# A change to a kernel

A Trainium2 kernel in raw Bass. Each change is traced through the code before it is run; then its result is given, and at the end why.

## The inputs

From the reference program:

~~~python
kernel_name = 'mk_adaln_d2_jaxref_r8_de1c9b'
~~~

The reference program's inputs, by name, type and shape:

~~~text
L0_attn_x: float32 [2, 1024, 256]
L0_attn_w_qkv: float32 [256, 768]
L0_attn_w_out: float32 [256, 256]
L0_ffn_wq_gate: int32 [704, 256]
L0_ffn_s_gate: float32 [704]
L0_ffn_wq_up: int32 [704, 256]
L0_ffn_s_up: float32 [704]
L0_ffn_wq_down: int32 [256, 704]
L0_ffn_s_down: float32 [256]
L0_c: float32 [2, 256]
L0_wmod: float32 [256, 1536]
L1_attn_q_w: float32 [256, 256]
L1_attn_kv_w: float32 [128, 256]
L1_attn_c_w: float32 [256, 256]
L1_ffn_w_gate_up: float32 [2048, 256]
L1_ffn_w_proj: float32 [256, 1024]
L1_c: float32 [2, 256]
L1_wmod: float32 [256, 1536]
~~~

## The kernel

This version passes the check below. Parts that the changes do not touch are left out, as marked.

~~~python
import struct
from contextlib import ExitStack
import concourse.bass as bass
from concourse import mybir
F32 = mybir.dt.float32
BF16 = mybir.dt.bfloat16
I32 = mybir.dt.int32
ACT = mybir.ActivationFunctionType
ALU = mybir.AluOpType
AXIS_X = mybir.AxisListType.X
P = 128
B, T, D = 2, 1024, 256
TOK = B * T
NT = TOK // P
TILE = 512
NTILE = TOK // TILE
KT = TILE // P
CH = D // P
HEADS, DK = 16, 16
KV_HEADS = 4
GROUP = 4
# ... lines 22 to 29 left out
TERNARY_GROUP = 64
# ... lines 31 to 36 left out
M_ROW = TERMS * DK
KROWS = M_ROW + PARTS
SLOTS = 3
MASKED = -1e30
SA, CA, GA, SB, CB, GB = range(6)
def bf16_value(x):
    bits = struct.unpack("<I", struct.pack("<f", x))[0]
    bits = (bits + 0x7FFF + ((bits >> 16) & 1)) & 0xFFFF0000
    return struct.unpack("<f", struct.pack("<I", bits))[0]
class Own:
    def __init__(self, eng, sem):
        self.eng, self.sem, self.n = eng, sem, 0
    def step(self, ins):
        self.n += 1
        ins.then_inc(self.sem, 1)
        self.eng.wait_ge(self.sem, self.n)
def exp_steps():
    out, diagonals = [], 0
    for half in range(QH):
# ... lines 56 to 65 left out
    for half in range(QH):
# ... lines 67 to 75 left out
TASKS = max_tasks()
# ... lines 77 to 117 left out
def adaln_two_layers(nc, x, w_qkv, w_out, gateT, upT, downT, s_gate, s_up, s_down, cT0, wmod0,
                     q_wT, kv_wT, c_wT, guT, projT, cT1, wmod1, rope_cos, rope_sin, out):
    with ExitStack() as ctx:
        nc.disable_value_cache = True
        def sem(name):
            return ctx.enter_context(nc.semaphore(name))
        def sb(name, shape, dt=F32):
            return ctx.enter_context(nc.sbuf_tensor(name, shape, dt))
        def carve(arena, at, shape, dt):
            n = 1
            for s in shape:
                n *= s
            size = {F32: 4, I32: 4, BF16: 2}[dt]
            v = arena[:, at // 4:(at + n * size) // 4]
            if dt != F32:
                v = v.bitcast(dt)
            if len(shape) == 1:
                return v
            names = "abcd"[:len(shape)]
            pattern = f"p ({' '.join(names)}) -> p {' '.join(names)}"
            return v.rearrange(pattern, **{names[i]: shape[i] for i in range(1, len(shape))})
# ... lines 139 to 146 left out
        st = sb("st", [P, 2, KT, 6])
        rstd = sb("rstd", [P, NT])
        rs_t = sb("rs_t", [P, 2, NT])
        modc = sb("modc", [P, 2, 4, CH, B])
        gb = sb("gb", [P, 2, B, D])
        wo = sb("wo", [P, 2, B, CH, D])
        sgu = sb("sgu", [P, 2, C0])
        w0 = sb("w0", [P, CH, 3 * D])
# ... lines 155 to 162 stand in the diff
        shared = sb("shared", [P, 8192])
        accs = sb("accs", [P, QH, TILE])
        mraw = sb("mraw", [P, 2, GROUP, 2 * KT])
        negm = sb("negm", [P, QH, GROUP, KT])
        mrow = sb("mrow", [GROUP * KT, QH, 2, P])
        mpart = sb("mpart", [GROUP * KT, QH, PARTS, P], BF16)
        rc = sb("rc", [P, QH, KT, GROUP])
        qs = carve(qs_a, 0, [SLOTS, QH, GROUP, TILE], BF16)
        ks = carve(ks_a, 0, [SLOTS, GROUP, T], BF16)
        prob = carve(shared, 0, [RING, GROUP, TILE], F32)
        qf = carve(shared, 0, [4, TILE], F32)
# ... lines 174 to 188 stand in the diff
        wd0 = carve(qs_a, 12288, [B, C0, D], F32)
        sdb = carve(qs_a, 24576, [1, D], F32)
        gsd = carve(qs_a, 25600, [B, D], F32)
        g0 = carve(shared, 0, [2, C0, TILE], F32)
        sl = carve(shared, 24576, [2, TILE], F32)
        gp = [carve(arena, 0, [PARTS, C1, TILE], BF16) for arena in (shared, ks_a)]
        hh = carve(shared, 28672, [2, TILE], F32)
        hp = carve(qs_a, 0, [PARTS, 2, CH, TILE], BF16)
        hr = carve(qs_a, 12288, [CH, TILE], F32)
        gr = carve(qs_a, 16384, [2, TILE], F32)
        sq = carve(qs_a, 20480, [2, TILE], F32)
        ss = carve(qs_a, 24576, [2, TILE], F32)
        yt = carve(qs_a, 28672, [2, D], F32)
        rms = sb("rms", [P, 4, KT])
        ps = ctx.enter_context(nc.psum_tensor("ps", [P, 8, TILE], F32))
        qd = nc.dram_tensor("q_parts", [2, PARTS, D, TOK], BF16, kind="Internal").ap()
# ... lines 205 to 218 stand in the diff
            names = {}
            for n in ("p_xn p_tr p_hT q_mm q_ev q_free q_hi q_rest q_parts v_mm v_ev qr_sw qr_cos "
                      "ld mr0 mr1 mx_mm mx_red mc sx ex dg pv vb ac rcs "
                      "o_tr o_hT y_mm y_add f_xn f_tr f_hT hp_hi hp_rest hp_ready gu_mm sil gmul "
                      "g_hi g_rest g_parts sqs ssum d_mm d_add d_t w_conv").split():
                names[n] = sem(f"{n}_{L}")
# ... lines 225 to 233 stand in the diff
            def chunks(w):
# ... lines 235 to 257 stand in the diff
                    sp.dma_start(rope[:, 0, :], rope_cos).then_inc(rope_in, 16)
                    sp.dma_start(rope[:, 1, :], rope_sin).then_inc(rope_in, 16)
                def store_parts(n):
                    for u in range(QU[L]):
# ... lines 262 to 264 left out
                        sp.dma_start(dst[L, :, P * c:P * c + rows, TILE * n:TILE * (n + 1)]
# ... lines 266 to 292 left out
                store_parts(0)
                store_parts(1)
# ... lines 295 to 300 stand in the diff
                load(1, 1)
                barrier(sp, 1 + 4 * L)
# ... lines 303 to 307 left out
                with sp.Fori(0, UNITS - SLOTS) as i:
                    rows_out(i + 1, (i + 1) % SLOTS)
                    sp.wait_ge(s["pv"], NSTEP * (i + 1) + RING)
                    sp.wait_ge(s["ld"], LOADED * (i + SLOTS))
                    load(i + SLOTS, i % SLOTS)
                with sp.Fori(UNITS - SLOTS, UNITS - 1) as i:
# ... lines 314 to 319 stand in the diff
                    sp.dma_start(sdb[:, 0, :], s_down).then_inc(ffn_in, 16)
                barrier(sp, 3 + 4 * L)
                if L == 1:
                    for n in range(NTILE):
                        sp.wait_ge(s["d_add"], KT * (n + 1))
                        sp.dma_start(out.rearrange("b t d -> (b t) d")[TILE * n:TILE * (n + 1), :]
                                     .rearrange("(k p) d -> p k d", p=P),
                                     xres[:, KT * n:KT * (n + 1), :]).then_inc(stored, 16)
                    sp.wait_ge(stored, 16 * NTILE)
                barrier(sp, 4 + 4 * L)
# ... lines 330 to 342 stand in the diff
            for L in range(2):
                for b in range(B):
# ... lines 345 to 359 stand in the diff
                if n >= 1:
                    pe.wait_ge(s[ph + "_hT"], CH * n)
                for c in range(CH):
                    for k in range(KT):
                        mm = pe.transpose(ps[:, c, P * k:P * (k + 1)], src(n, k)[:, P * c:P * (c + 1)], ident[:, :])
                mm.then_inc(s[ph + "_tr"], 1)
            def project(L, n):
                s, w = S[L], (w0, w1)[L]
                pe.wait_ge(s["p_hT"], CH * (n + 1))
                for u in range(QU[L]):
# ... lines 370 to 372 left out
                    for k in range(CH):
                        mm = pe.matmul(ps[0:rows, 2 + u, :], w[:, k, P * u:P * u + rows], hT[:, n % 2, k, :],
                                       start=(k == 0), stop=(k == CH - 1))
                    mm.then_inc(s["q_mm"], 1)
                v_at, v_n = (2 * D, D) if L == 0 else (D + KV_HEADS * DK, KV_HEADS * DK)
                for j in range(2):
                    if n >= 1:
                        pe.wait_ge(s["v_ev"], 2 * (n - 1) + j + 1)
                    for t in range(2):
                        for k in range(CH):
                            mm = pe.matmul(ps[:, 6 + j, t * D:t * D + v_n],
                                           hT[:, n % 2, k, P * (2 * j + t):P * (2 * j + t + 1)],
                                           w[:, k, v_at:v_at + v_n], start=(k == 0), stop=(k == CH - 1))
                    mm.then_inc(s["v_mm"], 1)
            def use_bank(L, unit, slot, before, n, what):
# ... lines 388 to 391 left out
                if isinstance(what, int):
                    mm = max_task(L, unit, slot, TASKS[what], bank)
                else:
                    half = what[1]
                    pe.wait_ge(s["ac"], 2 * unit + half + 1)
                    for k in range(KT):
                        mm = pe.transpose(ps[:, bank, P * k:P * (k + 1)], accs[:, half, P * k:P * (k + 1)], ident[:, :])
                mm.then_inc(s["mx_mm"], 1)
            def max_task(L, unit, slot, what, bank):
# ... lines 401 to 408 left out
                at = half * TILE if kind == "tail" else 0
                for j, h in enumerate(heads):
                    mm = pe.matmul(ps[:, bank, n * j:n * (j + 1)], qs[0:M_ROW, slot, half, h, P * q:P * (q + 1)],
                                   ks[0:M_ROW, slot, 0 if L else h, at:at + n],
                                   start=(j == 0), stop=(kind == "full"), skip_group_check=True)
                if kind == "tail":
                    for j, h in enumerate(heads):
                        mm = pe.matmul(ps[:, bank, n * (j + 1) - P:n * (j + 1)], identb[:, :], causal[:, 0, :],
# ... lines 417 to 482 left out
            def gate_up(L, n, c):
# ... lines 484 to 493 left out
                for m in range(2):
                    for k in range(CH):
                        if L == 0:
                            mm = pe.matmul(ps[:, bank + m, :], gu0[:, k, m, P * c:P * (c + 1)], hT[:, n % 2, k, :],
                                           start=(k == 0), stop=(k == CH - 1))
                            continue
                        for part in range(PARTS):
                            mm = pe.matmul(ps[:, bank + m, :],
# ... lines 502 to 504 left out
                mm.then_inc(s["gu_mm"], 1)
            def sum_squares(n):
# ... lines 507 to 509 left out
                for t in range(KT):
                    mm = pe.matmul(ps[:, 2 + 2 * (i % 2), t:t + 1], ss[:, n % 2, P * t:P * (t + 1)], ones[:, :],
                                   start=True, stop=True)
                mm.then_inc(s["gu_mm"], 1)
            def down(L, n):
# ... lines 515 to 519 left out
                for j in range(2):
                    if n >= 1:
                        pe.wait_ge(s["d_add" if L == 0 else "d_t"], (2 if L == 0 else KT) * (n - 1) + (j + 1 if L == 0 else 2 * j + 2))
                    for t in range(2):
                        tok = slice(P * (2 * j + t), P * (2 * j + t + 1))
                        o = ps[:, 6 + j, t * D:(t + 1) * D]
                        if L == 0:
                            for c in range(C0):
                                mm = pe.matmul(o, g0[:, n % 2, c, tok], wd0[:, n // 2, c, :],
                                               start=(c == 0), stop=(c == C0 - 1))
                        else:
                            for c in range(C1):
                                for part in range(PARTS):
                                    mm = pe.matmul(o, gp[n % 2][:, part, c, tok], wp1[:, c, :],
                                                   start=(c == 0 and part == 0),
                                                   stop=(c == C1 - 1 and part == PARTS - 1))
# ... lines 536 to 541 stand in the diff
                        turn(s, "p", n + 1, lambda n, k: xn[:, n % 2, k, :])
                    project(L, n)
                barrier(pe, 1 + 4 * L)
# ... lines 545 to 548 left out
                with pe.Fori(0, LOOPS) as i:
                    for r in range(SLOTS):
                        attend(L, i * SLOTS + r + 1, (r + 1) % SLOTS)
                attend(L, UNITS - 1, (UNITS - 1) % SLOTS, last=True)
                barrier(pe, 2 + 4 * L)
                turn(s, "o", 0, lambda n, k: attn[:, KT * n + k, :])
                for n in range(NTILE):
# ... lines 556 to 561 stand in the diff
                turn(s, "f", 0, lambda n, k: xn[:, n % 2, k, :])
                for n in range(NTILE):
                    if L == 0 and n + 1 < NTILE:
# ... lines 565 to 575 left out
                down(L, NTILE - 1)
                barrier(pe, 4 + 4 * L)
        @block.scalar
# ... lines 579 to 591 stand in the diff
                if n >= 2:
                    if ph == "p":
                        act.wait_ge(s["v_mm"], 2 * (n - 1))
# ... lines 595 to 600 left out
                for c in range(CH):
                    if ph == "o":
                        act.activation(hT[:, n % 2, c, :], ps[:, c, :], ACT.Copy).then_inc(s["o_hT"], 1)
                    else:
                        act.activation(hT[:, n % 2, c, :], ps[:, c, :], ACT.Identity,
                                       bias=modc[:, L, base, c, n // 2:n // 2 + 1],
                                       scale=modc[:, L, base + 1, c, n // 2:n // 2 + 1]).then_inc(s[ph + "_hT"], 1)
            def pieces(L, n):
                s = S[L]
                v_n = (D, KV_HEADS * DK)[L]
                for u in range(QU[L]):
# ... lines 612 to 615 left out
                    act.activation(qf[0:rows, u, :], ps[0:rows, 2 + u, :], ACT.Copy,
                                   scale=(DK ** -0.5 if u < 2 else 1.0)).then_inc(s["q_ev"], 1)
# ... lines 618 to 637 left out
            def silus(L, n):
                s = S[L]
                for c in range([C0, C1][L]):
# ... lines 641 to 646 left out
                    if L == 0:
                        act.activation(sl[:, m % 2, :], ps[:, 2 + 2 * (i % 2), :], ACT.Silu,
                                       scale=sgu[:, 0, c:c + 1]).then_inc(s["sil"], 1)
                    else:
                        act.activation(sl[:, m % 2, :], ps[:, 2 + 2 * (i % 2), :], ACT.Silu).then_inc(s["sil"], 1)
# ... lines 652 to 663 left out
            for L in range(2):
# ... lines 665 to 670 left out
                barrier(act, 1 + 4 * L)
                exps(L, 0, first=True)
                with act.Fori(1, UNITS) as i:
                    exps(L, i)
                copy_out(s, UNITS - 1, 1)
# ... lines 676 to 681 stand in the diff
                    act.wait_ge(s_in, 32)
                for n in range(NTILE):
# ... lines 684 to 686 left out
                barrier(act, 4 + 4 * L)
        @block.vector
        def _(dve):
            own = Own(dve, dve_own)
# ... lines 691 to 696 left out
            def statistics(n):
                for k in range(KT):
                    ins = dve.bn_stats(st[:, 0, k, :], xres[:, KT * n + k, :])
                own.step(ins)
                for k in range(KT):
                    ins = dve.bn_aggr(mv[:, KT * n + k, :], st[:, 0, k, :])
                own.step(ins)
                r = slice(KT * n, KT * (n + 1))
                own.step(dve.tensor_scalar(rs_t[:, 0, r], mv[:, r, 1], LN_EPS, None, ALU.add))
                rsqrt(rs_t[:, 0, r], rstd[:, r], rs_t[:, 1, r])
            def normalise(s, ph, n):
                if n >= 2:
                    dve.wait_ge(s[ph + "_tr"], n - 1)
                for k in range(KT):
                    t = KT * n + k
                    ins = dve.tensor_scalar(xn[:, n % 2, k, :], xres[:, t, :], mv[:, t, 0:1], rstd[:, t:t + 1],
                                            ALU.subtract, ALU.mult)
                ins.then_inc(s[ph + "_xn"], 1)
            dve.wait_ge(cs_ready, 1)
# ... lines 716 to 770 stand in the diff
                for u in range(U):
                    rows = KV_HEADS * DK if L and u == 2 else P
# ... lines 773 to 775 left out
                    if L:
                        dve.wait_ge(rope_in, 32)
# ... lines 778 to 785 left out
                for u in range(U):
# ... lines 787 to 789 left out
                    dve.tensor_tensor(qp[0:rows, u, 2, :], qf[0:rows, u, :], qp[0:rows, u, 1, :],
                                      ALU.subtract).then_inc(s["q_parts"], 1)
            def max_task(L, unit, before, n, i):
# ... lines 793 to 795 left out
                if what[0] == "turn":
                    dve.tensor_copy(mrow[:, what[1], 0, :], ps[0:GROUP * KT, bank, 0:P]).then_inc(s["mx_red"], 1)
# ... lines 798 to 822 left out
            def row_part(s, unit, half, j):
# ... lines 824 to 835 left out
                else:
                    dve.wait_ge(s["mc"], before + 3)
                    dve.tensor_tensor(mpart[:, half, 2, :], rest, mpart[:, half, 1, :], ALU.subtract).then_inc(s["mc"], 1)
            def divide(L, unit, half, before, n):
# ... lines 840 to 845 left out
                dve.tensor_tensor(attn[:, bass.ds(b * 2 * KT + half * KT, KT), bass.ds(g * GROUP * DK, GROUP * DK)]
# ... lines 847 to 849 left out
                                  ALU.mult).then_inc(s["mx_red"], 1)
# ... lines 851 to 860 left out
            for L in range(2):
                s = S[L]
# ... lines 863 to 869 stand in the diff
                    max_task(L, 0, 0, i, i)
                attend(L, 0, first=True)
# ... lines 872 to 874 left out
                barrier(dve, 2 + 4 * L)
                for n in range(NTILE):
                    for j in range(2):
                        dve.wait_ge(s["y_mm"], 2 * n + j + 1)
                        r = xres[:, KT * n + 2 * j:KT * n + 2 * j + 2, :].rearrange("p t d -> p (t d)")
                        dve.tensor_tensor(r, ps[:, 2 + j, :], r, ALU.add).then_inc(s["y_add"], 1)
                    dve.wait_ge(s["y_add"], 2 * (n + 1))
                    statistics(n)
                if L == 0:
                    dve.wait_ge(s_in, 32)
                    dve.wait_ge(ffn_in, 64)
                    for b in range(B):
                        own.step(dve.tensor_tensor(gsd[:, b, :], sdb[:, 0, :], gb[:, 0, b, :], ALU.mult))
                    dve.tensor_scalar(gu0[:, :, :, :].rearrange("p k m n -> p (k m n)"),
                                      graw[:, :, :, :].rearrange("p k m n -> p (k m n)"),
                                      -128.0, None, ALU.add).then_inc(s["w_conv"], 1)
                    for b in range(B):
                        ins = dve.scalar_tensor_tensor(out=wd0[:, b, :, :], in0=draw[:, :, :], scalar=-128.0,
                                                       in1=gsd[:, b, :].unsqueeze(1).to_broadcast([P, C0, D]),
                                                       op0=ALU.add, op1=ALU.mult)
                    ins.then_inc(s["w_conv"], 1)
# ... lines 896 to 901 stand in the diff
                            r = xres[:, KT * n + 2 * j:KT * n + 2 * j + 2, :].rearrange("p t d -> p (t d)")
                            dve.tensor_tensor(r, ps[:, 6 + j, :], r, ALU.add).then_inc(s["d_add"], 1)
                        dve.wait_ge(s["d_add"], 2 * (n + 1))
                        statistics(n)
                    for n in range(NTILE):
                        if n + 1 < NTILE:
                            normalise(s, "f", n + 1)
                        for c in range(C0):
                            m_ = C0 * n + c
                            if c == 0 and n >= 2:
                                dve.wait_ge(s["d_mm"], 2 * (n - 1))
                            dve.wait_ge(s["sil"], m_ + 1)
# ... lines 914 to 919 stand in the diff
                else:
                    def hidden_parts(n):
# ... lines 922 to 925 left out
                    def hidden_low_parts(n):
                        dve.wait_ge(s["hp_rest"], n + 1)
                        own.step(dve.tensor_copy(hp[:, 1, n % 2], hr))
                        dve.tensor_tensor(hp[:, 2, n % 2], hr, hp[:, 1, n % 2], ALU.subtract).then_inc(s["hp_ready"], 1)
                    def low_parts(m):
# ... lines 931 to 933 left out
                        dve.tensor_tensor(g[:, 2, :], gr[:, m % 2, :], g[:, 1, :], ALU.subtract).then_inc(s["g_parts"], 1)
                    def root_mean_square(n):
                        i = gate_use(1, n, C1)
                        dve.wait_ge(s["gu_mm"], i + 1)
                        dve.tensor_scalar(rms[:, 0, :], ps[:, 2 + 2 * (i % 2), 0:KT],
                                          1.0 / HID1, RMS_EPS, ALU.mult, ALU.add).then_inc(s["gmul"], 1)
                        dve.wait_ge(s["gmul"], i + 1)
                        rsqrt(rms[:, 0, :], rms[:, 1, :], rms[:, 2, :])
                    def scale_out(n):
                        for t in range(KT):
# ... lines 944 to 946 left out
                            dve.scalar_tensor_tensor(out=yt[:, t % 2, :], in0=ps[:, 6 + t // 2, D * (t % 2):D * (t % 2 + 1)],
                                                     scalar=rms[:, 1, t:t + 1], in1=gb[:, 1, n // 2, :],
                                                     op0=ALU.mult, op1=ALU.mult).then_inc(s["d_t"], 1)
                    hidden_parts(0)
                    hidden_low_parts(0)
                    for n in range(NTILE):
                        if n + 1 < NTILE:
                            normalise(s, "f", n + 1)
                        for c in range(C1):
                            m_, i = C1 * n + c, gate_use(1, n, c)
# ... lines 957 to 965 left out
                            dve.tensor_copy(gp[n % 2][:, 0, c, :], hh[:, m_ % 2, :]).then_inc(s["g_hi"], 1)
# ... lines 967 to 979 left out
                barrier(dve, 4 + 4 * L)
        @block.gpsimd
        def _(pool):
            own = Own(pool, pool_own)
# ... lines 984 to 986 left out
            for v, x_ in ((ident[:, :], 0.0), (identb[:, :], 0.0), (causal[:, :, :], 0.0), (gones[:, :], 0.0),
                          (ones[:, :], 1.0), (vbuf[:, :, :, :], 1.0)):
                ins = pool.memset(v, x_)
            own.step(ins)
            own.step(pool.memset(gones[0:TERNARY_GROUP, 0:TERNARY_GROUP], 1.0))
            own.step(pool.memset(gones[TERNARY_GROUP:P, TERNARY_GROUP:P], 1.0))
            for m in (ident, identb):
                pool.affine_select(out=m[:, :], in_=m[:, :], compare_op=ALU.not_equal, fill=1.0, base=0,
# ... lines 995 to 1008 stand in the diff
                pool.tensor_copy(vbuf[:, KT * part:KT * (part + 1), 0:n, 0:DK],
                                 vall[:, bass.ds(b * 2 * KT + KT * part, KT), bass.ds(g * n * DK, n * DK)]
                                 .rearrange("p k (h e) -> p k h e", e=DK)).then_inc(S[L]["vb"], 1)
            def attend(L, unit, first=False, last=False):
                s = S[L]
                for k in range(NSTEP):
                    if STEPS[k][3]:
                        for pair in range(2):
# ... lines 1017 to 1019 left out
                            pool.affine_select(out=v, in_=v, compare_op=ALU.is_ge, fill=0.0, base=0,
# ... lines 1021 to 1023 left out
                        copy_values(L, unit, 1)
                    if k == NSTEP - PV_LAG and not last:
                        pool.wait_ge(s["pv"], NSTEP * unit + 2 * KT + RING)
# ... lines 1027 to 1034 stand in the diff
                for n in range(NTILE):
                    if L:
                        if n == 0:
                            pool.wait_ge(rope_in, 32)
                        else:
                            pool.wait_ge(s["q_rest"], U * n)
                        for u in range(U):
# ... lines 1042 to 1045 left out
                            pool.tensor_tensor(x_, x_, rope[0:rows, 0, TILE * (n % 2):TILE * (n % 2 + 1)],
                                               ALU.mult).then_inc(s["qr_cos"], 1)
                        pool.wait_ge(s["qr_cos"], U * (n + 1))
                    for u in range(U):
                        rows = KV_HEADS * DK if L and u == 2 else P
                        pool.wait_ge(s["q_hi"], U * n + u + 1)
# ... lines 1052 to 1057 stand in the diff
                attend(L, 0, first=True)
                with pool.Fori(1, UNITS - 1) as i:
                    attend(L, i)
# ... lines 1061 to 1066 stand in the diff
                        if n:
                            pool.wait_ge(s["hp_ready"], n)
                        pool.tensor_tensor(hr, hT[:, n % 2], hp[:, 0, n % 2], ALU.subtract).then_inc(s["hp_rest"], 1)
                    def add_out(n):
                        for t in range(KT):
                            pool.wait_ge(s["d_t"], KT * n + t + 1)
                            r = xres[:, KT * n + t, :]
                            pool.tensor_tensor(r, r, yt[:, t % 2, :], ALU.add).then_inc(s["d_add"], 1)
                    rest_of_input(0)
                    for n in range(NTILE):
                        for c in range(C1):
                            m_ = C1 * n + c
                            pool.wait_ge(s["g_hi"], m_ + 1)
                            if m_ >= 2:
                                pool.wait_ge(s["g_parts"], m_ - 1)
                            pool.tensor_tensor(gr[:, m_ % 2, :], hh[:, m_ % 2, :], gp[n % 2][:, 0, c, :],
                                               ALU.subtract).then_inc(s["g_rest"], 1)
                            if c == 3 and n + 1 < NTILE:
                                rest_of_input(n + 1)
                            pool.wait_ge(s["sqs"], m_ + 1)
                            if c == 0:
                                if n >= 2:
                                    pool.wait_ge(s["gu_mm"], gate_use(1, n - 2, C1) + 1)
                                pool.tensor_copy(ss[:, n % 2, :], sq[:, m_ % 2, :]).then_inc(s["ssum"], 1)
                            else:
                                pool.wait_ge(s["ssum"], m_)
                                pool.tensor_tensor(ss[:, n % 2, :], ss[:, n % 2, :], sq[:, m_ % 2, :],
                                                   ALU.add).then_inc(s["ssum"], 1)
# ... lines 1095 to 1099 left out
def _arrays(i):
# ... lines 1101 to 1108 left out
    sign = np.where(np.arange(P) % 2, 1, -1).astype(np.float32)[:, None]
    arrays = dict(
# ... lines 1111 to 1114 left out
        q_wT=a["L1_attn_q_w"].T, kv_wT=a["L1_attn_kv_w"].T, c_wT=a["L1_attn_c_w"].T,
        guT=a["L1_ffn_w_gate_up"].T, projT=a["L1_ffn_w_proj"].T, cT1=a["L1_c"].T, wmod1=a["L1_wmod"],
# ... lines 1117 to 1130 left out
~~~

## The check

Each version is built for the chip and then run in the instruction-level simulator with its race detector on. The run must end, and the outputs must be finite and agree with the reference within bounds. A version can fail by a data race, a semaphore race, a deadlock, NaN or inf, wrong values, a read of memory that it has not written, or a refusal by the build. The simulator fills memory that was never written with NaN and refuses most reads of bytes that still belong to an earlier tile.

## Change 1, to the kernel above

~~~diff
--- before.py
+++ after.py
@@ -155,8 +155,10 @@
         w1 = sb("w1", [P, CH, D + 2 * KV_HEADS * DK])
         gu1 = sb("gu1", [P, CH, 2 * HID1], BF16)
         wp1 = sb("wp1", [P, C1, D], BF16)
-        attn = sb("attn", [P, NT, D])
-        vall = sb("vall", [P, NT, D])
+        attn_a = sb("attn_a", [P, NT * D])
+        vall_a = sb("vall_a", [P, NT * D])
+        attn = carve(attn_a, 0, [NT, D], F32)
+        vall = carve(vall_a, 0, [NT, D], F32)
         vbuf = sb("vbuf", [P, 2 * KT, GROUP, 2 * DK])
         qs_a = sb("qs_a", [P, 8192])
         ks_a = sb("ks_a", [P, 8192])
@@ -174,15 +176,18 @@
         qp = carve(shared, 8192, [4, PARTS, TILE], BF16)
         swapped = carve(shared, 20480, [2, TILE], F32)
         rope = carve(shared, 24576, [2, T], F32)
-        wm = carve(ks_a, 0, [2, CH, 6 * D], F32)
-        gones = sb("gones", [P, P], BF16)
+        wm = [carve(attn_a, 0, [CH, 6 * D], F32), carve(shared, 20480, [CH, 6 * D], F32)]
         ct = sb("ct", [P, 2, CH, B])
         cs = sb("cs", [P, 2, CH, B])
-        csb = carve(ks_a, 24576, [2, CH, B, P], F32)
-        ga = carve(ks_a, 28672, [2 * B, D], F32)
-        gtmp = carve(shared, 0, [2, D], F32)
-        raw1 = carve(qs_a, 0, [12, TILE], F32)
-        tern = carve(shared, 4096, [8, TILE], BF16)
+        csb = carve(attn_a, 12288, [2, CH, B, P], F32)
+        graw_mod = carve(qs_a, 0, [2 * B, 2, D], F32)
+        gtmp = carve(qs_a, 8192, [2, 2 * D], F32)
+        ga = carve(ks_a, 24576, [2 * B, D], F32)
+        gones = sb("gones", [P, P], BF16)
+        raw1 = carve(ks_a, 0, [12, TILE], F32)
+        tsc = carve(vall_a, 0, [12, TILE], BF16)
+        tabs = carve(vall_a, 12288, [2, TILE], BF16)
+        above = carve(vall_a, 12288, [2, 2, TILE], BF16)
         graw = carve(shared, 0, [CH, 2, HP0], I32)
         draw = carve(shared, 12288, [C0, D], I32)
         gu0 = carve(qs_a, 0, [CH, 2, HP0], F32)
@@ -205,14 +210,16 @@
         kd = nc.dram_tensor("k_parts", [2, PARTS, D, TOK], BF16, kind="Internal").ap()
         phase_end = sem("phase_end")
         tick = sem("tick")
-        x_in, c_in, s_in, w_in, raw_in, ffn_in, rope_in = (sem(n) for n in (
-            "x_in", "c_in", "s_in", "w_in", "raw_in", "ffn_in", "rope_in"))
+        c_in, s_in, w0_in, w1_in, wo_in, raw_in, ffn_in, rope_in = (sem(n) for n in (
+            "c_in", "s_in", "w0_in", "w1_in", "wo_in", "raw_in", "ffn_in", "rope_in"))
+        x_in = [sem(f"x_in{n}") for n in range(NTILE)]
+        wm_in = [sem(f"wm_in{L}") for L in range(2)]
         dve_own, act_own, pool_own = sem("dve_own"), sem("act_own"), sem("pool_own")
         consts = sem("consts")
-        cs_ready, csb_ready, mod_mm, gate_mm, gates_ready, wo_ready = (sem(n) for n in (
-            "cs_ready", "csb_ready", "mod_mm", "gate_mm", "gates_ready", "wo_ready"))
-        t_cast, t_abs, t_sign, t_sum, t_scale, t_done = (sem(n) for n in (
-            "t_cast", "t_abs", "t_sign", "t_sum", "t_scale", "t_done"))
+        cs_ready, csb_ready, mod_mm, mod_ready, gate_mm, gate_out, gates_ready = (sem(n) for n in (
+            "cs_ready", "csb_ready", "mod_mm", "mod_ready", "gate_mm", "gate_out", "gates_ready"))
+        t_cast, t_abs, t_sum, t_scale, t_above, t_done = (sem(n) for n in (
+            "t_cast", "t_abs", "t_sum", "t_scale", "t_above", "t_done"))
         stored = sem("stored")
         S = []
         for L in range(2):
@@ -225,9 +232,12 @@
             names["q_out"] = [sem(f"q_out{u}_{L}") for u in range(4)]
             S.append(names)
         QU = [4, 3]
+        def tern_chunk(i):
+            return gu1[:, i // 4, TILE * (i % 4):TILE * (i % 4 + 1)] if i < 8 else \
+                wp1[:, 2 * (i - 8):2 * (i - 7), :].rearrange("p c n -> p (c n)")
         def barrier(eng, k):
             eng.drain().then_inc(phase_end, 1)
-            eng.wait_ge(phase_end, 5 * (k + 1))
+            eng.wait_ge(phase_end, 5 * k)
         block = ctx.enter_context(nc.Block())
         @block.sync
         def _(sp):
@@ -235,23 +245,23 @@
                 return w.rearrange("(k p) n -> p k n", p=P)
             sp.dma_start(ct[:, 0], chunks(cT0)).then_inc(c_in, 16)
             sp.dma_start(ct[:, 1], chunks(cT1)).then_inc(c_in, 16)
-            sp.dma_start(wm[:, 0], chunks(wmod0)).then_inc(w_in, 16)
-            sp.dma_start(wm[:, 1], chunks(wmod1)).then_inc(w_in, 16)
-            for n in range(NTILE):
+            def load_x(n):
                 sp.dma_start(xres[:, KT * n:KT * (n + 1), :],
                              x.rearrange("b t d -> (b t) d")[TILE * n:TILE * (n + 1), :]
-                             .rearrange("(k p) d -> p k d", p=P)).then_inc(x_in, 16)
-            sp.dma_start(w0[:, :, :], chunks(w_qkv)).then_inc(w_in, 16)
-            sp.dma_start(w1[:, :, 0:D], chunks(q_wT)).then_inc(w_in, 16)
-            sp.dma_start(w1[:, :, D:], chunks(kv_wT)).then_inc(w_in, 16)
+                             .rearrange("(k p) d -> p k d", p=P)).then_inc(x_in[n], 16)
+            load_x(0)
+            sp.dma_start(wm[0], chunks(wmod0)).then_inc(wm_in[0], 16)
+            sp.dma_start(wm[1], chunks(wmod1)).then_inc(wm_in[1], 16)
+            sp.dma_start(w0[:, :, :], chunks(w_qkv)).then_inc(w0_in, 16)
+            for n in range(1, NTILE):
+                load_x(n)
             for L, w in enumerate((w_out, c_wT)):
                 for b in range(B):
-                    sp.dma_start(wo[:, L, b], chunks(w)).then_inc(w_in, 16)
+                    sp.dma_start(wo[:, L, b], chunks(w)).then_inc(wo_in, 16)
+            sp.dma_start(w1[:, :, 0:D], chunks(q_wT)).then_inc(w1_in, 16)
+            sp.dma_start(w1[:, :, D:], chunks(kv_wT)).then_inc(w1_in, 16)
             sp.dma_start(sgu[:, 0, :], s_gate).then_inc(s_in, 16)
             sp.dma_start(sgu[:, 1, :], s_up).then_inc(s_in, 16)
-            sp.dma_start(raw1[:, 0:8, :].rearrange("p (k c) n -> p k (c n)", k=CH), chunks(guT)).then_inc(raw_in, 16)
-            sp.dma_start(raw1[:, 8:12, :].rearrange("p c (a n) -> p (c a) n", a=2), chunks(projT)).then_inc(raw_in, 16)
-            barrier(sp, 0)
             for L in range(2):
                 s = S[L]
                 if L:
@@ -295,6 +305,8 @@
                 for u in range(QU[L]):
                     sp.wait_ge(s["q_out"][u], 16 * QH)
                 store_parts(2)
+                if L == 0:
+                    sp.wait_ge(gates_ready, 1)
                 load(0, 0)
                 store_parts(3)
                 sp.wait_ge(s["ld"], LOADED)
@@ -314,6 +326,8 @@
                     rows_out(i + 1, (i + 1) % SLOTS)
                 barrier(sp, 2 + 4 * L)
                 if L == 0:
+                    sp.dma_start(raw1[:, 0:8, :].rearrange("p (k c) n -> p k (c n)", k=CH), chunks(guT)).then_inc(raw_in, 16)
+                    sp.dma_start(raw1[:, 8:12, :].rearrange("p c (a n) -> p (c a) n", a=2), chunks(projT)).then_inc(raw_in, 16)
                     for i, w in enumerate((gateT, upT)):
                         sp.dma_start(graw[:, :, i, :], chunks(w)).then_inc(ffn_in, 16)
                     sp.dma_start(draw, chunks(downT)).then_inc(ffn_in, 16)
@@ -330,13 +344,13 @@
         @block.tensor
         def _(pe):
             pe.wait_ge(cs_ready, 1)
-            pe.wait_ge(w_in, 16 * 9)
             for L in range(2):
+                pe.wait_ge(wm_in[L], 16)
                 for i, m in enumerate((SA, CA, SB, CB)):
                     for c in range(CH):
                         at = ((L * 4 + i) * CH + c) * B
                         for k in range(CH):
-                            mm = pe.matmul(ps[:, 0, at:at + B], wm[:, L, k, m * D + c * P:m * D + (c + 1) * P],
+                            mm = pe.matmul(ps[:, 0, at:at + B], wm[L][:, k, m * D + c * P:m * D + (c + 1) * P],
                                            cs[:, L, k, :], start=(k == 0), stop=(k == CH - 1))
             mm.then_inc(mod_mm, 1)
             pe.wait_ge(csb_ready, 1)
@@ -345,15 +359,19 @@
                     for i, m in enumerate((GA, GB)):
                         for k in range(CH):
                             mm = pe.matmul(ps[:, 1 + 2 * L + b, i * D:(i + 1) * D], csb[:, L, k, b, :],
-                                           wm[:, L, k, m * D:(m + 1) * D], start=(k == 0), stop=(k == CH - 1))
+                                           wm[L][:, k, m * D:(m + 1) * D], start=(k == 0), stop=(k == CH - 1))
             mm.then_inc(gate_mm, 1)
             pe.wait_ge(consts, 1)
-            for i in range(12):
-                pe.wait_ge(t_abs, i + 1)
-                if i >= 2:
-                    pe.wait_ge(t_scale, i - 1)
-                pe.matmul(ps[:, 5 + i % 2, :], gones[:, :], tern[:, i % 2, :], start=True, stop=True).then_inc(t_sum, 1)
-            barrier(pe, 0)
+            pe.wait_ge(mod_ready, 1)
+            pe.wait_ge(gate_out, 2 * B)
+            pe.wait_ge(w0_in, 16)
+            def group_sums():
+                for i in range(12):
+                    pe.wait_ge(t_abs, i + 1)
+                    if i >= 2:
+                        pe.wait_ge(t_scale, i - 1)
+                    pe.matmul(ps[:, 4 + i % 2, :], gones[:, :], tabs[:, i % 2, :],
+                              start=True, stop=True).then_inc(t_sum, 1)
             def turn(s, ph, n, src):
                 if ph != "o":
                     pe.wait_ge(s[ph + "_xn"], n + 1)
@@ -536,6 +554,8 @@
                     mm.then_inc(s["d_mm"], 1)
             for L in range(2):
                 s = S[L]
+                if L:
+                    pe.wait_ge(w1_in, 32)
                 turn(s, "p", 0, lambda n, k: xn[:, n % 2, k, :])
                 for n in range(NTILE):
                     if n + 1 < NTILE:
@@ -556,6 +576,8 @@
                     if n + 1 < NTILE:
                         turn(s, "o", n + 1, lambda n, k: attn[:, KT * n + k, :])
                     out_project(L, n)
+                if L == 0:
+                    group_sums()
                 barrier(pe, 3 + 4 * L)
                 if L == 0:
                     pe.wait_ge(s["w_conv"], 2)
@@ -579,13 +601,25 @@
         def _(act):
             act.wait_ge(c_in, 32)
             act.activation(cs[:, :, :, :], ct[:, :, :, :], ACT.Silu).then_inc(cs_ready, 1)
-            for i in range(12):
-                act.wait_ge(t_cast, i + 1)
-                if i >= 2:
-                    act.wait_ge(t_done, i - 1)
-                act.activation(tern[:, i % 2, :], tern[:, 4 + i % 2, :], ACT.Abs).then_inc(t_abs, 1)
-                act.activation(tern[:, 2 + i % 2, :], tern[:, 4 + i % 2, :], ACT.Sign).then_inc(t_sign, 1)
-            barrier(act, 0)
+            act.wait_ge(gate_mm, 1)
+            for i in range(2 * B):
+                act.activation(graw_mod[:, i].rearrange("p g d -> p (g d)"), ps[:, 1 + i, :],
+                               ACT.Copy).then_inc(gate_out, 1)
+            act.wait_ge(mod_ready, 1)
+            def ternary_scales():
+                act.wait_ge(raw_in, 32)
+                for i in range(12):
+                    if i >= 2:
+                        act.wait_ge(t_sum, i - 1)
+                    act.activation(tabs[:, i % 2, :], raw1[:, i, :], ACT.Abs).then_inc(t_abs, 1)
+                    act.activation(tern_chunk(i), raw1[:, i, :], ACT.Copy).then_inc(t_cast, 1)
+                    if i >= 1:
+                        scale(i - 1)
+                scale(11)
+            def scale(i):
+                act.wait_ge(t_sum, i + 1)
+                act.activation(tsc[:, i, :], ps[:, 4 + i % 2, :], ACT.Copy,
+                               scale=1.0 / TERNARY_GROUP).then_inc(t_scale, 1)
             def features(L, ph, n, base):
                 s = S[L]
                 act.wait_ge(s[ph + "_tr"], n + 1)
@@ -676,6 +710,8 @@
                 barrier(act, 2 + 4 * L)
                 for n in range(NTILE):
                     features(L, "o", n, 0)
+                if L == 0:
+                    ternary_scales()
                 barrier(act, 3 + 4 * L)
                 features(L, "f", 0, 2)
                 if L == 0:
@@ -716,55 +752,25 @@
             dve.tensor_copy(csb[:, :, :, :, :].rearrange("p l k b q -> p (l k b) q"),
                             cs[:, :, :, :].rearrange("p l k b -> p (l k b)").unsqueeze(2)
                             .to_broadcast([P, 2 * CH * B, P])).then_inc(csb_ready, 1)
-            dve.wait_ge(x_in, 16 * NTILE)
-            for n in range(NTILE):
-                statistics(n)
+            dve.wait_ge(x_in[0], 16)
+            statistics(0)
             dve.wait_ge(mod_mm, 1)
             own.step(dve.tensor_copy(modc[:, :, :, :, :].rearrange("p l m c b -> p (l m c b)"),
                                      ps[:, 0, 0:2 * 4 * CH * B]))
             for L in range(2):
                 for i in (1, 3):
                     m = modc[:, L, i].rearrange("p c b -> p (c b)")
-                    ins = dve.tensor_scalar(m, m, 1.0, None, ALU.add)
-            own.step(ins)
-            dve.wait_ge(gate_mm, 1)
-            for L in range(2):
-                for b in range(B):
-                    for i in range(2):
-                        g = ps[:, 1 + 2 * L + b, i * D:(i + 1) * D]
-                        to = ga[:, 2 * L + b, :] if i == 0 else gb[:, L, b, :]
-                        own.step(dve.tensor_scalar(gtmp[:, 0, :], g, 0.0, 2.0, ALU.is_ge, ALU.mult))
-                        own.step(dve.tensor_scalar(gtmp[:, 0, :], gtmp[:, 0, :], -1.0, None, ALU.add))
-                        own.step(dve.tensor_tensor(gtmp[:, 1, :], g, gtmp[:, 0, :], ALU.mult))
-                        own.step(dve.scalar_tensor_tensor(out=to, in0=gtmp[:, 1, :], scalar=0.25, in1=gtmp[:, 0, :],
-                                                          op0=ALU.max, op1=ALU.mult))
-            dve.tensor_copy(gtmp[:, 0, 0:2], gtmp[:, 1, 0:2]).then_inc(gates_ready, 1)
-            dve.wait_ge(raw_in, 32)
-            def cast(i):
-                if i >= 2:
-                    dve.wait_ge(t_sign, i - 1)
-                dve.tensor_copy(tern[:, 4 + i % 2, :], raw1[:, i, :]).then_inc(t_cast, 1)
-            cast(0)
-            for i in range(12):
-                if i + 1 < 12:
-                    cast(i + 1)
-                a, sign, wb = tern[:, i % 2, :], tern[:, 2 + i % 2, :], tern[:, 4 + i % 2, :]
-                scale, m = tern[:, 6, :], tern[:, 7, :]
-                to = gu1[:, i // 4, TILE * (i % 4):TILE * (i % 4 + 1)] if i < 8 else \
-                    wp1[:, 2 * (i - 8):2 * (i - 7), :].rearrange("p c n -> p (c n)")
-                dve.wait_ge(t_sum, i + 1)
-                dve.tensor_scalar(scale, ps[:, 5 + i % 2, :], 1.0 / TERNARY_GROUP, bf16_value(1e-8),
-                                  ALU.mult, ALU.max).then_inc(t_scale, 1)
-                dve.wait_ge(t_scale, i + 1)
-                own.step(dve.scalar_tensor_tensor(out=m, in0=scale, scalar=0.5 + 2.0 ** -9, in1=a,
-                                                  op0=ALU.mult, op1=ALU.is_lt))
-                own.step(dve.tensor_tensor(m, m, scale, ALU.mult))
-                dve.wait_ge(t_sign, i + 1)
-                own.step(dve.tensor_tensor(m, m, sign, ALU.mult))
-                own.step(dve.tensor_tensor(m, m, wb, ALU.subtract))
-                dve.tensor_tensor(to, m, wb, ALU.add).then_inc(t_done, 1)
-                dve.wait_ge(t_done, i + 1)
-            barrier(dve, 0)
+                    own.step(dve.tensor_scalar(m, m, 1.0, None, ALU.add))
+            dve.drain().then_inc(mod_ready, 1)
+            def floor_gates(i):
+                g = graw_mod[:, i].rearrange("p g d -> p (g d)")
+                own.step(dve.tensor_scalar(gtmp[:, 0, :], g, 0.0, 2.0, ALU.is_ge, ALU.mult))
+                own.step(dve.tensor_scalar(gtmp[:, 0, :], gtmp[:, 0, :], -1.0, None, ALU.add))
+                own.step(dve.tensor_tensor(gtmp[:, 1, :], g, gtmp[:, 0, :], ALU.mult))
+                for h, to in enumerate((ga[:, i, :], gb[:, i // B, i % B, :])):
+                    r = slice(h * D, (h + 1) * D)
+                    own.step(dve.scalar_tensor_tensor(out=to, in0=gtmp[:, 1, r], scalar=0.25, in1=gtmp[:, 0, r],
+                                                      op0=ALU.max, op1=ALU.mult))
             def split(L, n):
                 s = S[L]
                 U = QU[L]
@@ -863,7 +869,18 @@
                 normalise(s, "p", 0)
                 for n in range(NTILE):
                     if n + 1 < NTILE:
+                        if L == 0:
+                            dve.wait_ge(x_in[n + 1], 16)
+                            statistics(n + 1)
                         normalise(s, "p", n + 1)
+                    if L == 0:
+                        if n == 0:
+                            dve.wait_ge(gate_out, 2 * B)
+                        if n < 2:
+                            for i in range(2 * n, 2 * n + 2):
+                                floor_gates(i)
+                        if n == 1:
+                            dve.tensor_copy(gtmp[:, 0, 0:2], gtmp[:, 1, 0:2]).then_inc(gates_ready, 1)
                     split(L, n)
                 barrier(dve, 1 + 4 * L)
                 for i in range(NTASK):
@@ -896,6 +913,16 @@
                 barrier(dve, 3 + 4 * L)
                 normalise(s, "f", 0)
                 if L == 0:
+                    def ternary_limits(i):
+                        scale, w = tsc[:, i, :], tern_chunk(i)
+                        half = 0.5 + 2.0 ** -9
+                        if i >= 2:
+                            dve.wait_ge(t_done, i - 1)
+                        own.step(dve.tensor_scalar(scale, scale, bf16_value(1e-8), None, ALU.max))
+                        dve.scalar_tensor_tensor(out=above[:, i % 2, 0], in0=scale, scalar=half, in1=w,
+                                                 op0=ALU.mult, op1=ALU.is_lt)
+                        dve.scalar_tensor_tensor(out=above[:, i % 2, 1], in0=scale, scalar=-half, in1=w,
+                                                 op0=ALU.mult, op1=ALU.is_gt).then_inc(t_above, 1)
                     def add_down(n):
                         for j in range(2):
                             dve.wait_ge(s["d_mm"], 2 * n + j + 1)
@@ -914,6 +941,8 @@
                             dve.scalar_tensor_tensor(out=g0[:, n % 2, c, :], in0=ps[:, 3 + 2 * (m_ % 2), :],
                                                      scalar=sgu[:, 1, c:c + 1], in1=sl[:, m_ % 2, :],
                                                      op0=ALU.mult, op1=ALU.mult).then_inc(s["gmul"], 1)
+                            if m_ % 2 == 0 and m_ // 2 < 12:
+                                ternary_limits(m_ // 2)
                             if c == DOWN_AT + 1 and n >= 1:
                                 add_down(n - 1)
                     add_down(NTILE - 1)
@@ -995,14 +1024,19 @@
                                    pattern=[[-1, P]], channel_multiplier=1)
             pool.affine_select(out=causal[:, :, :], in_=causal[:, :, :], compare_op=ALU.is_ge, fill=MASKED, base=0,
                                pattern=[[0, GROUP], [-1, P]], channel_multiplier=1).then_inc(consts, 1)
-            pool.wait_ge(w_in, 16 * 9)
-            pool.wait_ge(gates_ready, 1)
-            for L in range(2):
-                for b in range(B):
-                    ins = pool.tensor_tensor(wo[:, L, b], wo[:, L, b],
-                                             ga[:, 2 * L + b, :].unsqueeze(1).to_broadcast([P, CH, D]), ALU.mult)
-            own.step(ins)
-            barrier(pool, 0)
+            def gate_weights():
+                pool.wait_ge(wo_in, 16 * 4)
+                pool.wait_ge(gates_ready, 1)
+                for i in range(2 * B):
+                    pool.tensor_tensor(wo[:, i // B, i % B], wo[:, i // B, i % B],
+                                       ga[:, i, :].unsqueeze(1).to_broadcast([P, CH, D]), ALU.mult)
+            def ternary(i):
+                scale, w, over, under = tsc[:, i, :], tern_chunk(i), above[:, i % 2, 0], above[:, i % 2, 1]
+                pool.wait_ge(t_above, i + 1)
+                own.step(pool.tensor_tensor(over, over, under, ALU.subtract))
+                own.step(pool.tensor_tensor(over, over, scale, ALU.mult))
+                own.step(pool.tensor_tensor(over, over, w, ALU.subtract))
+                pool.tensor_tensor(w, over, w, ALU.add).then_inc(t_done, 1)
             def copy_values(L, unit, part):
                 b, g = unit // GROUPS, unit % GROUPS
                 n = GROUP if L == 0 else 1
@@ -1027,8 +1061,8 @@
                         copy_values(L, unit + 1, 0)
             for L in range(2):
                 s, U = S[L], QU[L]
-                if L == 0:
-                    own.step(pool.memset(ks_a[96:P, :].bitcast(BF16), 1.0))
+                pool.wait_ge(consts, 1)
+                own.step(pool.memset(ks_a[96:P, 0:SLOTS * GROUP * T // 2].bitcast(BF16), 1.0))
                 def part_of_pool(u, ready, n):
                     if U * n + u and (L and u != 1):
                         pool.wait_ge(s[ready], U * n + u)
@@ -1052,6 +1086,8 @@
                         part_of_pool(u, "q_rest", n)
                         pool.tensor_tensor(qf[0:rows, u, :], qf[0:rows, u, :], qp[0:rows, u, 0, :],
                                            ALU.subtract).then_inc(s["q_rest"], 1)
+                if L == 0:
+                    gate_weights()
                 barrier(pool, 1 + 4 * L)
                 copy_values(L, 0, 0)
                 copy_values(L, 0, 1)
@@ -1061,6 +1097,9 @@
                 attend(L, UNITS - 1, last=True)
                 barrier(pool, 2 + 4 * L)
                 barrier(pool, 3 + 4 * L)
+                if L == 0:
+                    for i in range(12):
+                        ternary(i)
                 if L == 1:
                     def rest_of_input(n):
                         pool.wait_ge(s["hp_hi"], n + 1)
~~~

### Trace

1. Hunks in order.
- attn and vall become carved arenas attn_a and vall_a.
- wm splits into attn_a and shared. csb goes to attn_a, graw_mod and gtmp to qs_a, ga and raw1 to ks_a, and tsc, tabs and above to vall_a.
- Semaphores are split: x_in[n], wm_in[L], w0_in, w1_in, wo_in, mod_ready, gate_out, t_above. wo_ready and t_sign go.
- tern_chunk is added, barrier 0 is removed, and barrier k waits for 5*k.
- SP reorders its loads, waits for gates_ready before load(0,0), and loads raw1 after barrier 2.
- PE takes per-load waits and moves the ternary sums to group_sums on banks 4 and 5.
- ACT copies the gates out of banks 1 to 4 and runs ternary_scales.
- DVE interleaves statistics, floor_gates and ternary_limits.
- Pool gains gate_weights, ternary and a memset in each layer.

2. Arena bytes.
- attn_a and vall_a hold 16*256*4 = 16384 bytes, as before.
- wm[0] is 2*1536*4 = 12288, so 0..12288. csb is 2*2*2*128*4 = 4096, so it ends at 16384.
- wm[1] is shared 20480..32768, the end of the arena. qf is 0..8192 and qp is 8192+4*3*512*2 = 20480, so neither meets wm[1]. swapped and rope do overlap it, but they belong to layer 1.
- graw_mod is qs_a 0..8192 and gtmp is 8192..12288.
- raw1 is ks_a 0..24576 and ga is 24576..28672. ks ends at 3*4*1024*2 = 24576.
- tsc is vall_a 0..12288, tabs 12288..14336, above 12288..16384.
The SBUF total is unchanged.

3. Barrier count: is 5*k right without barrier 0? Each engine now meets 1, 2, 3, 4 and then 5 to 8, so after the first one phase_end is 5 = 5*1, and after the last 40 = 5*8. All five engines show the pattern.

4. Among what was used behind barrier 0: constants, modc, wo, w0, w1 and xres.
- PE has `pe.wait_ge(consts, 1)`. That increment sits on the last Pool affine_select; each core finishes its earlier shares first, so ident is complete.
- modc is read by ACT after `act.wait_ge(mod_ready, 1)`. DVE raises it from a drain, after each update has had its own wait.
- w0 has w0_in at 16, and w1 has w1_in at 32 for two DMAs. wo has 16*4 for four DMAs, waited in gate_weights before Pool's drain at barrier 1; PE reads wo after barrier 2.
- xres is waited per tile: x_in[0] before statistics(0), then `x_in[n + 1]` before statistics(n+1).
- sgu keeps its s_in waits of 32 on ACT and DVE.

5. statistics(n+1) is now followed directly by normalise(n+1), which reads rstd. The Trainium skill's VectorE page says a same-engine read-after-write needs a semaphore, because the drain between operations does not make it safe. mv is awaited by `own.step(ins)`. The last write of rstd lies in rsqrt, whose body is left out, so its final wait cannot be read here. That is residual risk, not a printed fault.

6. PSUM at the start. Mod products fill bank 0 and gates fill banks 1 to 4. DVE reads bank 0 after mod_mm, and ACT reads banks 1..4 after gate_mm, with four gate_out increments. PE's first transpose targets banks 0 and 1 and project takes 2..7, after `pe.wait_ge(mod_ready, 1)` and `pe.wait_ge(gate_out, 2 * B)`, that is 4. While DVE reads bank 0, PE writes only 1..4. No bank is shared by two engines.

7. Could this start deadlock? DVE needs x_in[0] and mod_mm, then gives mod_ready. ACT needs gate_mm, gives gate_out, then waits for mod_ready. PE reaches gate_mm on wm_in, cs_ready and csb_ready, and DVE issues csb before its x wait. At n=0 DVE waits for gate_out, which ACT raised before any features call. No cycle forms.

8. floor_gates: n=0 handles i=0,1 and n=1 handles i=2,3, so ga and gb are full. Every step waits on own, so gtmp reuse is ordered. The closing tensor_copy increments gates_ready. SP's load(0,0) overwrites qs_a only after `sp.wait_ge(gates_ready, 1)`, and load(1,1) follows it. DVE reaches that copy before split(1), and store_parts(2) needs only later work, so SP's new wait is met. Pool reads ga before barrier 1; the memset spans columns 0:6144 words = 24576 bytes and stops at ga.

9. Does raw1 destroy the ones rows of ks? Yes: the DMA after barrier 2 overwrites partitions 96:128 too. In layer 1 Pool repeats `pool.memset(ks_a[96:P, ...` after barrier 4 and before barrier 5, where PE starts reading. ACT's reads of raw1 ended by barrier 3. ks loads occupy other rows, whether or not the layer 0 memset was unordered with load(0,0) in the passing kernel.

10. attn_a and shared reuse: PE's last reads of wm and csb precede its barrier 1, while attn and prob are written after it. vall_a: Pool's last copy_values precedes barrier 2; tsc and tabs are written after it. above overlaps tabs, but PE's tabs reads finish before barrier 3 and DVE writes above afterwards.

11. group_sums by hand.
- i=0: ACT raises t_abs to 1 and PE writes bank 4.
- i=1: ACT fills tabs 1, then scale(0) waits for t_sum 1 and raises t_scale to 1.
- i=2: ACT waits for t_sum 1 before reusing tabs 0, and PE waits for t_scale 1 before reusing bank 4.
- i=11: ACT waits for t_sum 10 and PE for t_scale 10; scale(10) then scale(11) end it.
Output projection uses banks 2 and 3 (y_add reads `ps[:, 2 + j, :]`) and turn uses 0 and 1, so 4 and 5 are free. ACT finishes all four "o" features first, so PE reaches group_sums.

12. ternary_limits: g0 occupies 24576 bytes, so C0 = 24576/(2*512*4) = 6 and m_ runs 0..23. Even m_ gives i = 0..11, all twelve. At i=2 DVE waits for t_done 1 before rewriting above slot 0, and at i=11 for 10. Pool waits for t_above i+1 and rewrites w after both comparisons. Pool has no other wait between barriers 3 and 4.

13. Values: over minus under is +1, 0 or -1, then times scale, minus w, plus w, in the old rounding order. Abs before or after bf16 rounding gives the same number. The floor applied to the bf16 mean also agrees with rounding after the max, as the floor is itself bf16. ACT reads PSUM and writes SBUF, and Pool touches SBUF only, so the operands are legal. tern_chunk covers gu1 2*2048 and wp1 8*256 exactly, both BF16.

14. Forecast. The riskiest new access is load(0,0) over graw_mod, closed by `sp.wait_ge(gates_ready, 1)`. Next is the lost ones rows, closed by the per-layer memset. Only the unseen end of rsqrt remains. The version is expected to pass.

Verdict before the run: it passes the check (chance of passing: 86 in 100).

### Result

The version passed the check.

## Why change 1 passed

A near version failed with a data race:

~~~text
RaceCondition: Serialization hazard (Pool instruction with Q7 core 6 writing SBUF partitions 96-111 then Pool instruction with Q7 core 0 writing SBUF partitions 96-111): the earlier instruction is Pool instruction #16 and engine Pool is only synchronized with Pool instructions through #12 when the current instruction issues; two Q7 cores both reading, or both writing, the same 16 SBUF partitions at the same time can corrupt data and hang the Pool engine (seen on trn2 hardware). Make the Pool engine wait for the earlier instruction's completion before it issues the current one.
Earlier instruction:
[cut]
~~~

From that version to this one:

~~~diff
--- before.py
+++ after.py
@@ -1062,4 +1062,5 @@
             for L in range(2):
                 s, U = S[L], QU[L]
+                pool.wait_ge(consts, 1)
                 own.step(pool.memset(ks_a[96:P, 0:SLOTS * GROUP * T // 2].bitcast(BF16), 1.0))
                 def part_of_pool(u, ready, n):
~~~

The weak point is the start of Pool's layer loop. The inline gating of `wo`, with its `own.step(ins)`, and `barrier(pool, 0)` no longer stand between the constant setup and `pool.memset(ks_a[96:P, ...` . In the starting kernel that wait on `pool_own` and the barrier, whose drain also had to finish, kept the memset behind every setup instruction.

The setup ends with `affine_select` on tiles that start at partition 0, where Q7 core 6 serves partitions 96-111. The memset starts at partition 96, so core 0 serves the same partitions. The buffers differ, but the message states the rule: two cores both writing the same 16 partitions need a completion wait before the later instruction issues. The Trainium skill's GPSIMD page adds that consecutive Pool instructions do not order the cores.

`pool.wait_ge(consts, 1)` supplies the wait, because the last `affine_select` on `causal` carries `.then_inc(consts, 1)`. Without that line the near version was synchronized only through #12 while #16 was outstanding. The cut message does not name the code, so #16 is likely that last `affine_select`. In layer 1 the earlier barriers, with their drains, already order the memset.

On a chip. No chip run of this version is shown, and a pass in the simulator leaves that open.

The trace in hindsight. No step decided it. Step 4 quoted `pe.wait_ge(consts, 1)` for PE only, step 8 checked only the memset's byte span, and Pool's own wait on `consts` was never tested, nor the pair of setup and memset. Step 14 named load(0,0) as the riskiest access; the near run shows a different one. Step 12 is false in "Pool has no other wait between barriers 3 and 4": `ternary` has three `own.step` waits per trip, 36 in twelve trips; they wait only on Pool's own work, so no deadlock follows. Step 9's "unordered with load(0,0)" rested on left-out lines and is not shown. Step 3's "All five engines show the pattern" goes past the print, since no printed line shows Pool's fourth barrier. Step 5's doubt about `rsqrt` is settled in the simulator only.

To carry over. When a change removes a wait or barrier between Pool instructions, compare the start partitions of the neighbours left on the queue: operands starting at 0 and at 96 that both cover partitions 96-111 put different Q7 cores on the same partitions even in different buffers, so where both are written, or both read, a completion wait or an explicit drain must stand between them.
